# A change to a kernel

A Trainium2 kernel in raw Bass. Each change is traced through the code before it is run; then its result is given, and at the end why.

## The inputs

From the reference program:

~~~python
kernel_name = 'mk_flamingo_gated_d4_seqx_r4_d1a5c8'
~~~

The reference program's inputs, by name, type and shape:

~~~text
x: float32 [2, 1024, 256]
ctx_1024: float32 [2, 64, 256]
fside_BxS2_0: float32 [2, 64]
mask_BxSxS2_ik1: int32 [2, 1024, 64]
g_xattn: float32 [4]
g_ffn: float32 [4]
L0_xattn_Wq: float32 [256, 256]
L0_xattn_Wk: float32 [256, 256]
L0_xattn_Wv: float32 [256, 256]
L0_xattn_Wo: float32 [256, 256]
L0_ffn_Wg: float32 [8, 256]
L0_ffn_W1: float32 [8, 256, 1024]
L0_ffn_b1: float32 [8, 1024]
L0_ffn_W2: float32 [8, 1024, 256]
L0_ffn_b2: float32 [8, 256]
L1_xattn_Wq: float32 [256, 256]
L1_xattn_Wk: float32 [256, 256]
L1_xattn_Wv: float32 [256, 256]
L1_xattn_Wo: float32 [256, 256]
L1_ffn_ln1_w: float32 [256]
L1_ffn_ln2_w: float32 [256]
L1_ffn_Wq: float32 [256, 256]
L1_ffn_bq: float32 [256]
L1_ffn_Wk: float32 [256, 64]
L1_ffn_bk: float32 [64]
L1_ffn_Wv: float32 [256, 64]
L1_ffn_bv: float32 [64]
L1_ffn_qn_w: float32 [16]
L1_ffn_kn_w: float32 [16]
L1_ffn_Wg: float32 [16, 16]
L1_ffn_bg: float32 [16]
L1_ffn_Wo: float32 [256, 256]
L1_ffn_bo: float32 [256]
L1_ffn_Wr: float32 [256, 8]
L1_ffn_br: float32 [8]
L1_ffn_W1: float32 [8, 256, 1024]
L1_ffn_b1: float32 [8, 1024]
L1_ffn_W2: float32 [8, 512, 256]
L1_ffn_b2: float32 [8, 256]
L2_xattn_Wq: float32 [256, 256]
L2_xattn_bq: float32 [256]
L2_xattn_Wk: float32 [256, 256]
L2_xattn_bk: float32 [256]
L2_xattn_Wv: float32 [256, 256]
L2_xattn_bv: float32 [256]
L2_ffn_weight_q: int8 [256, 256]
L2_ffn_weight_scale: float32 [256]
L2_ffn_bias: float32 [256]
L3_xattn_ln_media_w: float32 [256]
L3_xattn_ln_media_b: float32 [256]
L3_xattn_ln_lat_w: float32 [256]
L3_xattn_ln_lat_b: float32 [256]
L3_xattn_Wq: float32 [256, 512]
L3_xattn_Wk: float32 [256, 512]
L3_xattn_Wv: float32 [256, 512]
L3_xattn_Wout: float32 [512, 256]
L3_ffn_gate_w: float32 [16, 256]
L3_ffn_w1: float32 [16, 128, 256]
L3_ffn_w2: float32 [16, 256, 128]
L3_ffn_sfc1: float32 [512, 256]
L3_ffn_sfc2: float32 [512, 256]
L3_ffn_sfc3: float32 [256, 512]
~~~

## The kernel

This version passes the check below. Parts that the changes do not touch are left out, as marked.

~~~python
from contextlib import ExitStack
import numpy as np
import concourse.bass as bass
from concourse import mybir
ALU = mybir.AluOpType
ACT = mybir.ActivationFunctionType
AX = mybir.AxisListType
F32 = mybir.dt.float32
F32R = mybir.dt.float32r
BF16 = mybir.dt.bfloat16
I32 = mybir.dt.int32
U32 = mybir.dt.uint32
I8 = mybir.dt.int8
NT = 16
# ... lines 15 to 30 left out
NSML = _layout(SML, [
# ... lines 32 to 37 left out
        self.sem, self.n = sem, 0
def settle(e, own, ins):
    own.n += 1
    ins.then_inc(own.sem, 1)
    e.wait_ge(own.sem, own.n)
def bc(ap, axis, n):
    v = ap.unsqueeze(axis)
    shape = list(v.shape)
    shape[axis] = n
    return v.broadcast_to(shape)
# ... lines 48 to 55 left out
def schedule3():
    out = []
    for u in range(138):
        now = []
        g1, g3, g2 = ([g for g in range(16) if 16 * (4 * (g // 8) + 3) + 4 * (g % 8 // 2) + 10 + g % 2 + j == u]
                      for j in (0, 2, 1))
        if 2 <= u < 130:
            now += [("turn", u - 2, 0), ("turn", u - 2, 1)]
        if 1 <= u < 129:
            now.append(("weigh", u - 1, 0))
        if u < 128:
            now.append(("score", u, 0))
        now += [("out1", g, 0) for g in g1]
        for n in range(64):
            if u in (2 * n + 5, 2 * n + 6):
                now.append(("value", n, u - 2 * n - 5))
        now += [("out3", g, 0) for g in g3]
        if 2 <= u < 130 and u % 2:
            now.append(("turn", u - 2, 2))
        now += [("out2", g, 0) for g in g2]
        if u % 4 == 3 and 2 <= (u + 5) // 4 < 32:
            now.append(("pq", (u + 5) // 4, 0))
        if u % 4 == 2 and (u + 2) // 4 < 32:
            now.append(("ctx", (u + 2) // 4, 0))
        if u < 112:
            now += [("pk", u // 16 + 1, c) for c in range(3) if u % 16 == (3, 4, 7)[c]]
            now += [("pv", u // 16 + 1, c) for c in range(3) if u % 16 == (8, 11, 12)[c]]
        out.append(now)
    return out
def banks3():
    bank, before, held = {}, {}, {}
    def take(step, b):
        bank[step], before[step] = b, held.get(b)
        held[b] = step
    for c in range(3):
        take(("pk", 0, c), c)
    for G in range(2):
        take(("pq", G, 0), 3 + G)
    for c in range(3):
        take(("pv", 0, c), c)
    n = 0
    for step in [("ctx", 0, 0)] + [s for now in schedule3() for s in now]:
        if step[0] not in ("weigh", "score", "value"):
            take(step, (4, 5, 7)[n % 3])
            n += 1
    return bank, before
def build(nc, d, out):
    with ExitStack() as ctx:
# ... lines 104 to 106 left out
        psum = ctx.enter_context(nc.psum_tensor("psum", [128, 8, 512], F32))
        def sem(name):
            return ctx.enter_context(nc.semaphore(name))
# ... lines 110 to 117 left out
        def view(off, *dims, mem=arena):
            n = int(np.prod(dims))
            v = mem[:, off:off + n]
            if len(dims) == 1:
                return v
            names = "abcdef"[:len(dims)]
            return v.rearrange(f"p ({' '.join(names)}) -> p {' '.join(names)}",
                               **{k: s for k, s in zip(names, dims)})
        def rview(off, *dims):
            return view(off, *dims, mem=rounded)
        X = view(0, NT, 256)
        XN = view(4096, NT, 256)
        oXT, oAW, oW, oR, oC = 8192, 12288, 16384, 32768, 49152
        XT = view(oXT, 2, 2048)
# ... lines 132 to 134 left out
        oCTX = oS + NSML
        ctxT = view(oCTX, 2, 128)
        oT = oCTX + 256
# ... lines 138 to 142 left out
        MS = view(oT + 176, NT)
        TG = view(oT + 192, 8)
        NBD = view(oT + 201, 1)
# ... lines 146 to 150 left out
        ident, ones = cst("ident"), cst("ones")
        xn = lambda t: XN[:, t, :]
        xs = lambda t: X[:, t, :]
# ... lines 154 to 158 left out
        s_x, s_bn, s_rs, s_xn = sem("x_tile"), sem("bn_stats"), sem("rstd"), sem("xn_tile")
        s_tp, s_xt = sem("turned"), sem("xt_cols")
        def mm(e, o, l, r, start, stop):
            return e.matmul(o, l, r, start=start, stop=stop, skip_group_check=True)
        def dve_stats(e, t, src=xs):
            settle(e, dve, e.bn_stats(ST[:, t, :], src(t)))
            e.bn_aggr(MV[:, t, :], ST[:, t, :]).then_inc(s_bn, 1)
        def pool_rstd(e, n, t, eps=1e-5, scale=1.0):
            e.wait_ge(s_bn, n)
            settle(e, pool, e.tensor_scalar(VE[:, t:t + 1], MV[:, t, 1:2], scale, eps, ALU.mult, ALU.add))
            e.tensor_tensor(RS[:, t:t + 1], VE[:, t:t + 1], cst("nhalf")[:, 0:1], ALU.pow).then_inc(s_rs, 1)
        def dve_norm(e, n, t, src=xs):
# ... lines 171 to 179 left out
        def pe_turn(e, r, i, need, src=xn):
# ... lines 181 to 245 left out
        VP = view(oR + 6144, 2, 8, 34)
# ... lines 247 to 249 left out
        SMS = [[view(oR + 7520 + 64 * b + 8 * i, 8) for i in range(3)] for b in range(2)]
        RC = view(oR + 7544, 2, 16)
        ON = view(oXT, 2, 256)
# ... lines 253 to 255 left out
        SXA = view(oR + 8192, 2, 1024)
# ... lines 257 to 263 left out
        s_kv, s_kb, s_vp, s_vz = sem("kv_prod"), sem("kb_ready"), sem("vp_ready"), sem("vp_blank")
        s_qp, s_q = sem("q_prod"), sem("q_ready")
        s_sc, s_mx, s_sb, s_ex = sem("scores"), sem("maxima"), sem("shifted"), sem("exps")
        s_vs, s_te, s_ea, s_ed = sem("v_scaled"), sem("e_turned"), sem("e_kept_a"), sem("e_kept_d")
        s_pv, s_on, s_to, s_ot, s_wo = sem("values"), sem("o_normed"), sem("o_turned"), sem("o_kept"), sem("o_prod")
# ... lines 269 to 388 left out
        def pe_weigh0(e, p):
# ... lines 390 to 394 left out
            for c in range(2):
                for i in range(2):
                    q = 2 * (p % 4) + i
                    rows = slice(32 * (q % 4), 32 * (q % 4) + 32)
# ... lines 399 to 408 left out
        def act_weigh0(e, n):
            b, q = n // 8, n % 8
            e.wait_ge(s_mx, n + 1)
            e.activation(ETS[b][:, q, :].rearrange("p (a n) -> p a n", a=2), scores0(n), ACT.Exp,
                         bias=SMS[b][0][:, q:q + 1], accum_out=SMS[b][1][:, q:q + 1]).then_inc(s_ex, 1)
# ... lines 414 to 535 left out
        def dve_xattn(e, L):
# ... lines 537 to 540 left out
            for i in range(NT + 5):
# ... lines 542 to 544 left out
                if 0 <= t < NT:
                    bk = 2 * (t % 2)
                    sv = SXA[:, t % 2, :].rearrange("p (h l) -> p h l", h=16)
# ... lines 548 to 573 left out
        def pool_xattn(e, L):
            pool_heads(e, L)
            lag = 5 if L == 1 else 3
            for i in range(1, NT + lag):
                t = i - 1
                if t < NT:
                    sv = SXA[:, t % 2, :].rearrange("p (h l) -> p h l", h=16)
# ... lines 581 to 776 left out
        def act_rows(e, x):
            for j in range(3):
                src, hi, lo = rows_parts(j)
                e.wait_ge(s_tu, 3 * x + j + 1)
                act_hi(e, hi, src, s_xpa)
        def dve_rows(e, x):
            for j in range(3):
                src, hi, lo = rows_parts(j)
                e.wait_ge(s_xpa, 3 * x + j + 1)
                dve_lo(e, lo, src, hi, s_xpd)
        def act_ffn0(e):
# ... lines 788 to 799 left out
            for x in range(8):
                for f in range(8):
# ... lines 802 to 805 left out
                    e.activation(hf.rearrange("p (c n) -> p c n", c=2), psum[:, bk:bk + 2, 0:270], ACT.Gelu,
                                 bias=sml("b1c")[:, 8 * x + f:8 * x + f + 1]).then_inc(s_gelu, 1)
# ... lines 808 to 1023 left out
        def pe_qk_turn(e, t):
            bq, bk, pq, pk = turned1(t)
# ... lines 1026 to 1034 left out
        def turned1(t):
            bq, bk = 2 + 2 * (t % 2), 6 + t % 2
            pq = psum[0:96, bq:bq + 2, :].rearrange("p a n -> p (a n)").bitcast(BF16).rearrange("p (h n) -> p h n", h=16)
            pk = psum[0:96, bk, 0:256].bitcast(BF16).rearrange("p (h n) -> p h n", h=4)
# ... lines 1039 to 1068 left out
        def pe_ffn1(e):
# ... lines 1070 to 1114 left out
            def turn(j):
# ... lines 1116 to 1173 left out
        def act_ffn1(e):
# ... lines 1175 to 1208 left out
            for u in range(len(UNITS) + 8):
                if u < len(UNITS):
                    b, j, qc, kt = UNITS[u]
                    n = 512 * (qc + 1) - max(512 * qc, 128 * kt)
                    for h in range(2):
# ... lines 1214 to 1217 left out
                        e.activation(PT[:, u % 3, 2 * h:2 * h + 2, 0:n], psum[:, bk:bk + 2, 0:n], ACT.Exp,
                                     bias=NBD[:, 0:1]).then_inc(s_ae, 1)
# ... lines 1220 to 1223 left out
            for t in range(NT):
# ... lines 1225 to 1227 left out
                e.activation(view(o + 12288 + 256 * (t % 2), 256), xn(t), ACT.Square,
                             accum_out=MS[:, t:t + 1]).then_inc(s_sm, 1)
# ... lines 1230 to 1233 left out
            def keep(j):
# ... lines 1235 to 1237 left out
                for k in range(2):
                    m = e.activation(f1_XGT[:, j % 2, k, :], psum[:, 0, 128 * k:128 * k + 128], ACT.Copy,
                                     scale=sml("ln2c")[:, k:k + 1])
# ... lines 1241 to 1448 left out
        m_CN = view(oW + 14848, 256)
# ... lines 1450 to 1470 left out
        def dve_mid(e):
# ... lines 1472 to 1487 left out
            for i in range(NT + 8):
# ... lines 1489 to 1515 left out
                if 0 <= t < NT:
                    pv = psum[:, 4, 0:272].rearrange("p (q n) -> p q n", q=8)
# ... lines 1518 to 1520 left out
                    e.tensor_tensor(m_ON[:, t % 2, :].rearrange("p (q h c) -> p q h c", q=8, h=2),
                                    pv[:, :, 0:32].rearrange("p q (h c) -> p q h c", h=2), bc(rc, 3, 16),
                                    ALU.mult).then_inc(s_on, 1)
                    e.wait_ge(s_on, PVB[2] + t + 1)
                    e.scalar_tensor_tensor(out=xs(t), in0=m_ON[:, t % 2, :], scalar=TG[:, 2:3], in1=xs(t), op0=ALU.mult,
                                           op1=ALU.add).then_inc(s_x, 1)
                    e.wait_ge(s_x, 64 + after2(t))
                    dve_stats(e, t)
                t = i
                if t < NT:
# ... lines 1531 to 1535 left out
                    e.tensor_scalar(MX[:, t % 2, :], MX[:, t % 2, :], NEG * 1e-10, None, ALU.max).then_inc(s_mx, 1)
        def pool_mid(e):
# ... lines 1538 to 1543 left out
            pool_rstd(e, 65, 15)
            pool_heads(e, 2)
            for t in range(4, NT + 4):
                if t < NT:
                    if t >= 8:
                        e.wait_ge(s_x, 48 + t - 7)
                    pool_gather(e, yb1, f1_SLI, t, m_G[:, t % 8, :], t % 8)
                pool_rstd(e, 65 + t - 3, t - 4)
            for i in range(NT + 7):
                t = i - 6
                if 0 <= t < NT:
                    pool_rstd(e, 81 + after8(t), t, 1e-10, 1.0 + 1e-5)
# ... lines 1556 to 1560 left out
                if 0 <= t < NT:
                    pool_rstd(e, 81 + after2(t), t)
                t = i
                if t < NT:
                    sv = SXA[:, t % 2, :].rearrange("p (h l) -> p h l", h=16)
                    e.wait_ge(s_mx, 32 + t + 1)
                    e.tensor_tensor(sv, sv, bc(MX[:, t % 2, :], 2, 64), ALU.subtract).then_inc(s_sb, 1)
        def pe_turn6(e, i):
            pt = psum[:, 7, :].rearrange("p (t k q) -> p t k q", t=2, k=2)
            e.wait_ge(s_xn, 81 + after8(2 * i + 1))
            if i:
                e.wait_ge(s_xt, 48 + i)
            for t in range(2):
                for k in range(2):
                    m = e.transpose(pt[:, t, k, :], xn(2 * i + t)[:, 128 * k:128 * k + 128], ident)
            m.then_inc(s_tp, 1)
        def act_turn6(e, i):
            pt = psum[:, 7, :].rearrange("p (t k q) -> p t k q", t=2, k=2)
            ov = XT[:, :, 256 * i:256 * i + 256].rearrange("p k (t q) -> p t k q", t=2)
            e.wait_ge(s_tp, 48 + i + 1)
            for k in range(2):
                m = e.activation(ov[:, :, k, :], pt[:, :, k, :], ACT.Identity, bias=sml("lbc")[:, k:k + 1],
                                 scale=sml("lwc")[:, k:k + 1])
            m.then_inc(s_xt, 1)
        def pe_mid(e):
# ... lines 1586 to 1588 left out
            e.wait_ge(s_xt, 48)
            for i in range(NT + 9):
                t = i
                if t < NT:
                    e.wait_ge(s_scp, t) if t else e.wait_ge(s_vp, 3)
                    for k in range(2):
                        mm(e, psum[:, k, :], qT[:, k, 128 * t:128 * t + 128], KB[:, k, t // 8, :], True, False)
                        m = mm(e, psum[:, k, :].rearrange("p (h l) -> p h l", h=8), idb, bc(m_AM[:, t, :], 1, 8), False, True)
                    m.then_inc(s_sc, 1)
# ... lines 1598 to 1606 left out
                if 0 <= t < NT:
                    e.wait_ge(s_ex, 32 + t + 1)
                    if t:
                        e.wait_ge(s_ea, 16 + t)
                    for q in range(8):
                        m = e.transpose(psum[:, 2 + q // 4, 128 * (q % 4):128 * (q % 4) + 128],
                                        EXA[:, t % 2, 128 * q:128 * q + 128], ident)
                    m.then_inc(s_te, 1)
                t = i - 3
                if 0 <= t < NT:
                    e.wait_ge(s_ea, 16 + t + 1)
                    if t:
                        e.wait_ge(s_on, PVB[2] + t)
                    for q in range(8):
                        m = mm(e, psum[:, 4, 34 * q:34 * q + 34], EV[:, t % 2, q, :], VP[:, t // 8, q, :], True, True)
                    m.then_inc(s_pv, 1)
# ... lines 1623 to 1633 left out
        def act_mid(e):
            act_heads(e, 2)
            e.wait_ge(s_mk, 2)
            for i in range(NT + 9):
                t = i
                if t < NT:
                    e.wait_ge(s_sc, 32 + t + 1)
                    if t >= 2:
                        e.wait_ge(s_ex, 32 + t - 1)
                    e.activation(SXA[:, t % 2, :], psum[:, 0:2, :].rearrange("p a n -> p (a n)"), ACT.Copy).then_inc(s_scp, 1)
                t = i - 1
                if 0 <= t < NT:
                    e.wait_ge(s_sb, 16 + t + 1)
                    if t >= 2:
                        e.wait_ge(s_te, 32 + t - 1)
                    e.activation(EXA[:, t % 2, :], SXA[:, t % 2, :], ACT.Exp).then_inc(s_ex, 1)
                t = i - 2
                if 0 <= t < NT:
                    e.wait_ge(s_te, 32 + t + 1)
                    if t >= 2:
                        e.wait_ge(s_pv, PVB[2] + t - 1)
                    e.activation(EV[:, t % 2].rearrange("p q n -> p (q n)"), psum[:, 2:4, :].rearrange("p a n -> p (a n)"),
                                 ACT.Copy).then_inc(s_ea, 1)
                t = i - 4
                if 0 <= t < NT:
                    e.wait_ge(s_q1, t + 1)
                    if t >= 3:
                        e.wait_ge(s_qtu, t - 2)
                    e.activation(m_QH[:, t % 3, :], m_Q1[:, t % 3, :], ACT.Identity, bias=NMAG).then_inc(s_qh, 1)
                    e.wait_ge(s_qtu, t + 1)
                    if t >= 3:
                        e.wait_ge(s_qm, t - 2)
                    e.activation(m_QTT[:, t % 3].rearrange("p k n -> p (k n)"), psum[:, 5, 0:128].bitcast(BF16),
                                 ACT.Copy).then_inc(s_qk, 1)
# ... lines 1668 to 1948 stand in the diff
            e.wait_ge(s_xn, 65)
            for k in range(2):
                m = e.transpose(psum[:, 5, 128 * k:128 * k + 128], x3_CN[:, 128 * k:128 * k + 128], ident)
            m.then_inc(s_tp, 1)
# ... lines 1953 to 1960 stand in the diff
                m = e.activation(x3_CT[:, k, :], psum[:, 5, 128 * k:128 * k + 128], ACT.Identity,
# ... lines 1962 to 1991 stand in the diff
        f3_w = o + 8192
        f3_Lg, f3_W12 = view(f3_w + 3200, NT, 16), view(f3_w + 3456, 2, NT)
        f3_GW = view(oT + 378, 16)
        f3_SLOT, f3_SLI = view(f3_w + 3488, 32), view(f3_w + 3520, 32).bitcast(U32)
        f3_S1 = view(f3_w + 3600, 2, 512)
        f3_q = f3_w + 4624
        f3_XG, f3_XGT, f3_H = view(f3_q, 4, 256), view(f3_q + 1024, 3, 2, 128), view(f3_q + 1792, 2, 128)
        f3_HTT, f3_Y, f3_SGM = view(f3_q + 2048, 2, 128), view(f3_q + 2304, 3, 256), view(f3_q + 3072, 2, 128)
        f3_G = view(oW + 4096, 8, 256)
        s_sg, s_hs = sem("shared_gate"), sem("shared_h")
        RIN3, ROUT3 = (320, 304, 0, 0), (416, 384, 208)
        def sp_ffn3(e):
            def load(j):
                if j >= 4:
                    e.wait_ge(s_bt, 23 + j - 3)
                e.dma_start(f3_XG[:, j % 4, :], xb3[128 * j:128 * j + 128, :]).then_inc(s_rin[j % 4], 16)
            e.wait_ge(s_sct[2], 16 * 32)
            for j in range(4):
                load(j)
# ... lines 2011 to 2017 left out
        def pe_shared(e, c):
            for f in range(4):
                n = 4 * c + f
                b1 = 2 * (n % 2) + 2
                e.wait_ge(s_xt, 57 + 2 * c + 2)
                if n >= 2:
                    e.wait_ge(s_hs, n - 1)
                for i, w in enumerate((f3_F1, f3_F2)):
                    for k in range(2):
                        m = mm(e, psum[:, b1 + i, :], w[:, k, 128 * f:128 * f + 128], XT[:, k, 512 * c:512 * c + 512],
# ... lines 2028 to 2042 left out
        def dve_shared(e, c):
            for f in range(4):
                n = 4 * c + f
                sv, b1 = f3_S1[:, n % 2, :], 2 * (n % 2) + 2
                e.wait_ge(s_sg, n + 1)
                settle(e, dve, e.tensor_tensor(sv, psum[:, b1, :], sv, ALU.mult))
                e.wait_ge(s_up, 64 + 2 * n + 2)
                e.tensor_tensor(f3_HS[:, f, 512 * c:512 * c + 512], psum[:, b1 + 1, :], sv, ALU.mult).then_inc(s_hs, 1)
            for t in range(4 * c, 4 * c + 4):
                e.wait_ge(s_dn, 40 + t + 1)
                e.scalar_tensor_tensor(out=xs(t), in0=psum[:, 6 + t % 2, 0:256], scalar=TG[:, 7:8], in1=xs(t), op0=ALU.mult,
                                       op1=ALU.add).then_inc(s_yd, 1)
        def pe_ffn3(e):
# ... lines 2056 to 2062 left out
            def turn(j):
# ... lines 2064 to 2066 left out
                for k in range(2):
                    m = e.transpose(psum[:, j % 2, 128 * k:128 * k + 128], f3_XG[:, j % 4, 128 * k:128 * k + 128], ident)
# ... lines 2069 to 2078 left out
            def lift(j):
# ... lines 2080 to 2082 left out
                e.transpose(psum[:, 4 + j % 2, 0:128], f3_H[:, j % 2, :], ident).then_inc(s_bl, 1)
# ... lines 2084 to 2090 left out
            turn(0)
            turn(1)
            e.wait_ge(s_wm, 192)
            for j in range(NB3 + 2):
                if j < NB3:
                    up(j)
                if j + 2 < NB3:
                    turn(j + 2)
# ... lines 2099 to 2107 left out
        def act_ffn3(e):
# ... lines 2109 to 2111 left out
            e.activation(f3_GW, f3_GW, ACT.Exp).then_inc(s_ge, 1)
            for c in range(2):
                act_shared(e, c)
            def keep(j):
# ... lines 2116 to 2118 left out
                e.activation(f3_XGT[:, j % 3, :, :].rearrange("p k n -> p (k n)"), psum[:, j % 2, 0:256],
                             ACT.Copy).then_inc(s_bx, 1)
# ... lines 2121 to 2210 left out
        def _(e):
# ... lines 2212 to 2226 left out
        def _(e):
# ... lines 2228 to 2242 left out
        def _(e):
# ... lines 2244 to 2258 left out
        def _(e):
# ... lines 2260 to 2274 left out
        def _(e):
# ... lines 2276 to 2311 left out
def lay_out(i):
    f = lambda n: np.asarray(i[n])
    tok = lambda a: np.ascontiguousarray(a.reshape(16, 128, -1).transpose(1, 0, 2))
    rows = lambda a, k: np.ascontiguousarray(a.reshape(k, 128, -1).transpose(1, 0, 2))
    a = {"cst": constants(), "x": tok(f("x"))}
    ctx = f("ctx_1024").reshape(128, 256)
# ... lines 2318 to 2393 left out
~~~

## The check

Each version is built for the chip and then run in the instruction-level simulator with its race detector on. The run must end, and the outputs must be finite and agree with the reference within bounds. A version can fail by a data race, a semaphore race, a deadlock, NaN or inf, wrong values, a read of memory that it has not written, or a refusal by the build. The simulator fills memory that was never written with NaN and refuses most reads of bytes that still belong to an earlier tile.

## Change 1, to the kernel above

~~~diff
--- before.py
+++ after.py
@@ -1668,281 +1668,219 @@
                 if i >= 9 and i % 2:
                     act_turn6(e, (i - 9) // 2)
         x3_WQ, x3_WK, x3_WV = view(oW, 2, 512), view(oW + 1024, 2, 512), view(oW + 2048, 2, 512)
-        x3_WO = view(oW + 3072, 4, 256)
-        x3_KS, x3_VS = rview(o, 2, 2, 1088), rview(o + 4352, 2, 18, 128)
-        x3_OE, x3_P, x3_CN = view(o + 8960, 4, 1024), view(o + 13056, 3, 1088), m_CN
-        x3_QS = [rview(a, 2, 2, 256) for a in (oAW, oAW + 1024)]
-        x3_PT = [rview(oW + 4096 + 4096 * i, 2, 8, 256) for i in range(3)]
-        x3_PC = [rview(4096 + 512 + 512 * i, 2, 1, 256) for i in range(3)]
-        x3_CS, x3_CT, x3_LO = view(4096, 2, 256), view(oCTX, 2, 128), view(4096 + 3328, 2, 256)
-        x3_ON, x3_OTT = view(oAW + 2048, 2, 512), view(oAW + 3072, 4, 128)
-        x3_MXC = view(oAW + 3584, 128)
-        x3_NM, x3_SM, x3_SC = (view(oAW + 3584 + 128 * i, NT, 8) for i in range(1, 4))
-        N8 = view(oT + 200, 1)
-        STEPS3 = schedule3()
-        BANK3, BEFORE3 = banks3()
-        KV3 = [("pk", 0, c) for c in range(3)] + [("pv", 0, c) for c in range(3)] \
-            + [s for now in STEPS3 for s in now if s[0] in ("pk", "pv")]
-        KV3_AT = {s: n + 1 for n, s in enumerate(KV3)}
-        KV3_KEPT = {s: sum(2 if x[0] == "pk" else 1 for x in KV3[:n + 1]) for n, s in enumerate(KV3)}
-        s_kvh, s_kvl, s_ql, s_qc = sem("kv_high"), sem("kv_low"), sem("q_low_part"), sem("q_doubled")
-        s_cx, s_cm, s_cs = sem("ctx_scores"), sem("ctx_maxima"), sem("ctx_kept")
-        s_lo, s_oe, s_to1 = sem("value_low"), sem("value_sum"), sem("oe_turned")
-        def unit3(u):
-            c, h, t = u // 4 % 4, u // 2 % 2, u % 2
-            return u // 64, u // 16 % 4, c, 2 * (u // 16 % 4) + h, 2 * c + t
-        def turn3_at(u, g):
-            return 5 * (u // 2) + (2 * (u % 2) + g if g < 2 else 4) + 1
-        def kv3_src(pr, c):
-            b = pr // 4
-            return XT[:, :, 1024 * b + 512 * c:1024 * b + 512 * c + 512] if c < 2 else x3_CT[:, :, 64 * b:64 * b + 64]
-        def k3_parts(pr, c, a):
-            n = 512 if c < 2 else 64
-            return [x3_KS[64 * i:64 * i + 64, pr % 2, a, 512 * c:512 * c + n] for i in (a, 1 - a)]
-        def v3_parts(pr, c):
-            rows, n = (128, 8) if c < 2 else (64, 2)
-            w = x3_VS[0:rows, pr % 2, 8 * c:8 * c + n, :]
-            src = psum[0:rows, BANK3["pv", pr, c], 0:64 * n].rearrange("p (x d) -> p x d", d=64)
-            return src, w[:, :, 0:64], w[:, :, 64:128]
-        def q3_first(G, part, a):
-            return x3_QS[G % 2][64 * a:64 * a + 64, part, a, :]
-        def q3_second(G, part, a):
-            return x3_QS[G % 2][64 * (1 - a):64 * (1 - a) + 64, part, a, :]
-        def turn3_dst(u, g):
-            n, t = divmod(u, 2)
-            if g < 2:
-                return (psum[:, BANK3["turn", u, g], :].rearrange("p (i n) -> p i n", n=128),
-                        x3_PT[n % 3][:, :, 4 * g:4 * g + 4, 128 * t:128 * t + 128])
-            return psum[0:64, BANK3["turn", u, g], 0:256], x3_PC[n % 3][0:64, :, 0, :]
-        def places3(u):
-            b, p, c, h, t = unit3(u)
-            bk = 2 * (u % 2)
-            sv = psum[:, bk:bk + 2, :].rearrange("p a n -> p (a n)")
-            return 8 * b + t, h, sv, x3_NM[:, 8 * b + t, h:h + 1]
-        def value3_at(n):
-            b, p, c, h, _ = unit3(2 * n)
-            return b, p, c, h, x3_OE[64 * (n % 2):64 * (n % 2) + 64, p, 256 * c:256 * c + 256], x3_LO[0:64, n % 2, :]
-        def pe_bank3(e, step):
-            s = BEFORE3[step]
-            if s is None:
+        x3_WO, x3_CN, x3_CT = view(oW + 3072, 4, 256), m_CN, view(oCTX, 2, 128)
+        x3_OE = view(4096, 4, 1024)
+        x3_QF, x3_QR = view(oAW, 3, 512), rview(oAW + 1536, 3, 512)
+        x3_MR, x3_ONE = rview(oAW + 3072, 512), rview(oAW + 3584, 128)
+        x3_KF, x3_KR, x3_VF = view(o, 2, 1088), rview(o + 2176, 2, 1088), view(o + 4352, 2, 9, 128)
+        x3_P, x3_AC = view(o + 6656, 4, 2, 512), view(o + 10752, 2, 2, 512)
+        x3_SM, x3_RC = view(o + 12800, 512), view(o + 13312, 512)
+        x3_MX, x3_M1, x3_NM = view(o + 13824, 4, 2, 3), view(o + 13848, 4, 2), view(o + 13856, 4, 65)
+        s_mi, s_mo = sem("side_made"), sem("side_kept")
+        s_am, s_ar = sem("rough_scores"), sem("rough_maxima")
+        s_pa, s_oc = sem("keys_summed"), sem("values_kept")
+        FIRST3 = [("k", 0, 0), ("k", 0, 1), ("k", 0, 2), ("q", 0, 0), ("v", 0, 0), ("v", 0, 1), ("v", 0, 2), ("q", 1, 0),
+                  ("m", 0, 0)]
+        def side3(G, j):
+            n = G // 2
+            if j == 1 and G:
+                return ("s", G - 1, 0)
+            if j == 2 and G + 2 < 16:
+                return ("q", G + 2, 0)
+            if 3 <= j <= 5 and n + 1 < 8:
+                return ("v" if G % 2 else "k", n + 1, j - 3)
+            if 6 <= j <= 7 and G >= 7 and (G - 1) // 2 % 4 == 3:
+                return ("o", G - 1, j - 6)
+            if j == 8 and G + 1 < 16:
+                return ("m", G + 1, 0)
+            return None
+        SIDE3 = FIRST3 + [side3(G, j) for G in range(16) for j in range(9) if side3(G, j)] + [("s", 15, 0), ("o", 15, 0),
+                                                                                               ("o", 15, 1)]
+        SIDE3_AT = {s: i for i, s in enumerate(SIDE3)}
+        SIDE3_KEPT = {s: sum({"k": 2, "q": 2, "o": 0}.get(x[0], 1) for x in SIDE3[:i + 1]) for i, s in enumerate(SIDE3)}
+        def block3(G):
+            return G // 8, G // 2 % 4, G % 2
+        def tiles3(G, i):
+            t = 8 * (G // 8) + 4 * (G % 2) + 2 * i
+            return t, t + 1
+        def side_bank3(s):
+            i = SIDE3_AT[s]
+            return i if i < 8 else 7
+        def pe_side3(e, s):
+            kind, a, c = s
+            i, bk = SIDE3_AT[s], side_bank3(s)
+            if i >= 8:
+                was = SIDE3[i - 1]
+                e.wait_ge(s_x, 96 + SIDE_OUT3[was]) if was[0] == "o" else e.wait_ge(s_mo, SIDE3_KEPT[was])
+            if kind == "k":
+                b, p, n = a // 4, a % 4, 512 if c < 2 else 64
+                src = XT[:, :, 1024 * b + 512 * c:1024 * b + 512 * c + 512] if c < 2 else x3_CT[:, :, 64 * b:64 * b + 64]
+                for k in range(2):
+                    m = mm(e, psum[:, bk, 0:n], x3_WK[:, k, 128 * p:128 * p + 128], src[:, k, :], k == 0, k == 1)
+            elif kind == "v":
+                b, p, rows = a // 4, a % 4, 128 if c < 2 else 64
+                src = XT[:, :, 1024 * b + 512 * c:1024 * b + 512 * c + 512] if c < 2 else x3_CT[:, :, 64 * b:64 * b + 64]
+                for x in range(4 if c < 2 else 1):
+                    for k in range(2):
+                        m = mm(e, psum[0:rows, bk, 128 * x:128 * x + 128], src[:, k, rows * x:rows * x + rows],
+                               x3_WV[:, k, 128 * p:128 * p + 128], k == 0, k == 1)
+            elif kind == "q":
+                b, p, h = block3(a)
+                for k in range(2):
+                    m = mm(e, psum[:, bk, :], x3_WQ[:, k, 128 * p:128 * p + 128],
+                           XT[:, k, 1024 * b + 512 * h:1024 * b + 512 * h + 512], k == 0, k == 1)
+            elif kind == "m":
+                e.wait_ge(s_mx, 48 + a + 1)
+                for t in range(4):
+                    m = mm(e, psum[0:65, bk, 128 * t:128 * t + 128], x3_NM[:, t, :], ident, True, True)
+            elif kind == "s":
+                e.wait_ge(s_pa, 8 * a + 8)
+                for x in range(2):
+                    m = mm(e, psum[64 * x:64 * x + 64, bk, :], ones[:, 0:64], x3_AC[:, a % 2, x, :], True, True)
+            else:
+                e.wait_ge(s_on, 40 + a + 1)
+                for y, t in enumerate(tiles3(a, c)):
+                    for p in range(4):
+                        m = mm(e, psum[:, bk, 256 * y:256 * y + 256], x3_OE[:, p, 128 * (t % 8):128 * (t % 8) + 128],
+                               x3_WO[:, p, :], p == 0, p == 3)
+            m.then_inc(s_mi, 1)
+        SIDE_OUT3 = {("o", G, i): tiles3(G, i)[1] + 1 for G in (6, 7, 14, 15) for i in range(2)}
+        def act_side3(e, s):
+            kind, a, c = s
+            if kind == "o":
                 return
-            k, i, j = s
-            if k in ("pk", "pv"):
-                e.wait_ge(s_kvl, KV3_KEPT[s])
-            elif k == "pq":
-                e.wait_ge(s_ql, 2 * i + 2)
-            elif k == "ctx":
-                e.wait_ge(s_cs, i + 1)
-            elif k == "turn":
-                e.wait_ge(s_ed, 16 + turn3_at(i, j))
-            elif k == "out1":
-                e.wait_ge(s_on, 40 + i + 1)
-            elif k == "out2":
-                e.wait_ge(s_ot, 16 + i + 1)
+            bk = side_bank3(s)
+            e.wait_ge(s_mi, SIDE3_AT[s] + 1)
+            if kind == "k":
+                n = 512 if c < 2 else 64
+                e.activation(x3_KF[:, a % 2, 512 * c:512 * c + n], psum[:, bk, 0:n], ACT.Copy).then_inc(s_mo, 1)
+            elif kind == "v":
+                if c < 2:
+                    m = e.activation(x3_VF[:, a % 2, 4 * c:4 * c + 4, :].rearrange("p x n -> p (x n)"), psum[:, bk, :],
+                                     ACT.Copy)
+                else:
+                    m = e.activation(x3_VF[0:64, a % 2, 8, :], psum[0:64, bk, 0:128], ACT.Copy)
+                m.then_inc(s_mo, 1)
+            elif kind == "q":
+                e.activation(x3_QF[:, a % 3, :], psum[:, bk, :], ACT.Copy).then_inc(s_mo, 1)
+            elif kind == "m":
+                e.activation(x3_MR[0:65, :], psum[0:65, bk, :], ACT.Copy).then_inc(s_mo, 1)
             else:
-                e.wait_ge(s_x, 96 + i + 1)
-        def pe_step3(e, step):
-            kind, i, j = step
-            bk = BANK3.get(step)
-            if bk is not None:
-                pe_bank3(e, step)
-            if kind == "pk":
-                src, n = kv3_src(i, j), 512 if j < 2 else 64
-                for k in range(2):
-                    m = mm(e, psum[:, bk, 0:n], x3_WK[:, k, 128 * (i % 4):128 * (i % 4) + 128], src[:, k, :], k == 0, k == 1)
-                m.then_inc(s_kv, 1)
-            elif kind == "pv":
-                src, rows = kv3_src(i, j), 128 if j < 2 else 64
-                for a in range(4 if j < 2 else 1):
-                    for k in range(2):
-                        m = mm(e, psum[0:rows, bk, 128 * a:128 * a + 128], src[:, k, rows * a:rows * a + rows],
-                               x3_WV[:, k, 128 * (i % 4):128 * (i % 4) + 128], k == 0, k == 1)
-                m.then_inc(s_kv, 1)
-            elif kind == "pq":
-                b, p, c, _, _ = unit3(4 * i)
-                for k in range(2):
-                    m = mm(e, psum[:, bk, 0:256], x3_WQ[:, k, 128 * p:128 * p + 128],
-                           XT[:, k, 1024 * b + 256 * c:1024 * b + 256 * c + 256], k == 0, k == 1)
-                m.then_inc(s_qp, 1)
-            elif kind == "ctx":
-                e.wait_ge(s_qc, 4 * i + 4)
-                e.wait_ge(s_kvl, KV3_KEPT["pk", i // 4, 2])
-                for a in range(4):
-                    for part in range(2):
-                        m = mm(e, psum[:, bk, 64 * a:64 * a + 64],
-                               x3_QS[i % 2][:, part, a // 2, 128 * (a % 2):128 * (a % 2) + 128],
-                               x3_KS[:, i // 4 % 2, a // 2, 1024:1088], part == 0, part == 1)
-                m.then_inc(s_cx, 1)
-            elif kind == "score":
-                t, a, b0 = i % 2, i // 2 % 2, 2 * (i % 2)
-                e.wait_ge(s_qc, 4 * (i // 4) + 4)
-                e.wait_ge(s_kvl, KV3_KEPT["pk", i // 16, 1])
-                if i >= 2:
-                    e.wait_ge(s_ex, 48 + 2 * i - 3)
-                elif i == 0:
-                    e.wait_ge(s_kvl, KV3_KEPT["pv", 0, 1])
+                if a:
+                    e.wait_ge(s_on, 40 + a)
+                e.activation(x3_SM, psum[:, bk, :], ACT.Copy).then_inc(s_mo, 1)
+        def dve_side3(e, s):
+            kind, a, c = s
+            if kind in "vms":
+                return
+            bk = side_bank3(s)
+            e.wait_ge(s_mi, SIDE3_AT[s] + 1)
+            if kind == "k":
+                n = 512 if c < 2 else 64
+                e.tensor_copy(x3_KR[:, a % 2, 512 * c:512 * c + n], psum[:, bk, 0:n]).then_inc(s_mo, 1)
+            elif kind == "q":
+                e.tensor_copy(x3_QR[:, a % 3, :], psum[:, bk, :]).then_inc(s_mo, 1)
+            else:
+                for y, t in enumerate(tiles3(a, c)):
+                    e.scalar_tensor_tensor(out=xs(t), in0=psum[:, bk, 256 * y:256 * y + 256], scalar=TG[:, 3:4], in1=xs(t),
+                                           op0=ALU.mult, op1=ALU.add).then_inc(s_x, 1)
+                for t in tiles3(a, c):
+                    e.wait_ge(s_x, 96 + t + 1)
+                    dve_stats(e, t)
+        def rough3(G, i):
+            return (2, 3) if G == 0 and i % 2 else (5, 6)
+        def pe_rough3(e, G, i):
+            n, bk = G // 2, rough3(G, i)
+            if G:
+                e.wait_ge(s_ar, 2 * (9 * G + i) if i or G > 1 else 18)
+            elif i >= 2:
+                e.wait_ge(s_ar, 2 * i - 2)
+            for a in range(2):
+                r = slice(64 * a, 64 * a + 64)
+                if i == 0:
+                    for t in range(4):
+                        m = mm(e, psum[:, bk[a], 64 * t:64 * t + 64], x3_QR[r, G % 3, 128 * t:128 * t + 128],
+                               x3_KR[r, n % 2, 1024:1088], True, True)
                 else:
-                    e.wait_ge(s_kvl, KV3_KEPT["pv", 0, 2])
-                for part in range(2):
-                    for c in range(2):
-                        m = mm(e, psum[:, b0 + c, :], x3_QS[i // 4 % 2][:, part, a, 128 * t:128 * t + 128],
-                               x3_KS[:, i // 16 % 2, a, 512 * c:512 * c + 512], part == 0, part == 1)
-                m.then_inc(s_sc, 1)
-            elif kind == "turn":
-                e.wait_ge(s_ex, 48 + 2 * i + 2)
-                if j < 2:
-                    for a in range(4):
-                        m = e.transpose(psum[:, bk, 128 * a:128 * a + 128],
-                                        x3_P[:, i % 3, 512 * j + 128 * a:512 * j + 128 * a + 128], ident)
+                    t, c = (i - 1) // 2, (i - 1) % 2
+                    m = mm(e, psum[:, bk[a], :], x3_QR[r, G % 3, 128 * t:128 * t + 128],
+                           x3_KR[r, n % 2, 512 * c:512 * c + 512], True, True)
+                m.then_inc(s_am, 1)
+        def dve_rough3(e, G, i):
+            bk = rough3(G, i)
+            for a in range(2):
+                e.wait_ge(s_am, 2 * (9 * G + i) + a + 1)
+                if i == 0:
+                    m = e.tensor_reduce(x3_MX[:, :, a, 2], psum[:, bk[a], 0:256].rearrange("p (t l) -> p t l", t=4), AX.X,
+                                        ALU.max)
                 else:
-                    for a in range(2):
-                        m = e.transpose(psum[0:64, bk, 128 * a:128 * a + 128], x3_P[:, (i - 1 + a) % 3, 1024:1088], ident)
-                m.then_inc(s_te, 1)
-            elif kind == "value":
-                e.wait_ge(s_ed, 16 + turn3_at(2 * i + 1, 2))
-                e.wait_ge(s_kvl, KV3_KEPT["pv", i // 8, 2])
-                if i and j == 0:
-                    e.wait_ge(s_oe, i)
-                for a in (range(5) if j == 0 else range(5, 9)):
-                    w = x3_PT[i % 3][:, :, a, :] if a < 8 else x3_PC[i % 3][0:64, :, 0, :]
-                    for part in range(2):
-                        m = mm(e, psum[:, 6, 0:256], x3_VS[0:128 if a < 8 else 64, i // 8 % 2, 2 * a + i % 2, :], w[:, part, :],
-                               (a, part) == (0, 0), (a, part) == (8, 1))
-                if j:
-                    m.then_inc(s_pv, 1)
-            elif kind == "out1":
-                e.wait_ge(s_oe, 32 * (i // 8) + 24 + 2 * (i % 8 // 2) + 2)
-                for k in range(4):
-                    m = e.transpose(psum[:, bk, 128 * k:128 * k + 128],
-                                    x3_OE[:, k, 128 * (i % 8):128 * (i % 8) + 128], ident)
-                m.then_inc(s_to1, 1)
-            elif kind == "out2":
-                e.wait_ge(s_on, 40 + i + 1)
-                for k in range(4):
-                    m = e.transpose(psum[:, bk, 128 * k:128 * k + 128], x3_ON[:, i % 2, 128 * k:128 * k + 128], ident)
-                m.then_inc(s_to, 1)
-            elif kind == "out3":
-                e.wait_ge(s_ot, 16 + i + 1)
-                for k in range(4):
-                    m = mm(e, psum[:, bk, 0:256], x3_OTT[:, k, :], x3_WO[:, k, :], k == 0, k == 3)
-                m.then_inc(s_wo, 1)
-        def act_step3(e, step):
-            kind, i, j = step
-            bk = BANK3.get(step)
-            if kind == "pk":
-                n = 512 if j < 2 else 64
-                e.wait_ge(s_kv, 6 + KV3_AT[step])
-                for a in range(2):
-                    e.activation(k3_parts(i, j, a)[0], psum[64 * a:64 * a + 64, bk, 0:n], ACT.Copy).then_inc(s_kvh, 1)
-            elif kind == "pv":
-                src, hi, lo = v3_parts(i, j)
-                e.wait_ge(s_kv, 6 + KV3_AT[step])
-                e.activation(hi, src, ACT.Copy).then_inc(s_kvh, 1)
-            elif kind == "pq":
-                e.wait_ge(s_qp, 24 + i + 1)
-                for a in range(2):
-                    e.activation(q3_first(i, 0, a), psum[64 * a:64 * a + 64, bk, 0:256], ACT.Copy).then_inc(s_q, 1)
-            elif kind == "ctx":
-                e.wait_ge(s_cx, i + 1)
-                e.wait_ge(s_cm, i + 1)
-                if i >= 2:
-                    e.wait_ge(s_ex, 48 + 8 * (i - 1))
-                e.activation(x3_CS[:, i % 2, :], psum[:, bk, 0:256], ACT.Copy).then_inc(s_cs, 1)
-            elif kind == "weigh":
-                g, h, sv, nm = places3(i)
-                e.wait_ge(s_mx, 48 + i + 1)
-                if i >= 3:
-                    e.wait_ge(s_te, 48 + 5 * ((i - 3) // 2 + 1))
-                e.activation(x3_P[:, i % 3, 0:1024], sv, ACT.Exp, bias=nm, scale=0.125,
-                             accum_out=x3_SM[:, g, h:h + 1]).then_inc(s_ex, 1)
-                e.wait_ge(s_cs, i // 4 + 1)
-                e.activation(x3_P[:, i % 3, 1024:1088], x3_CS[:, i // 4 % 2, 64 * (i % 4):64 * (i % 4) + 64], ACT.Exp,
-                             bias=nm, scale=0.125, accum_out=x3_SC[:, g, h:h + 1]).then_inc(s_ex, 1)
-            elif kind == "turn":
-                src, dst = turn3_dst(i, j)
-                e.wait_ge(s_te, 48 + turn3_at(i, j))
-                e.activation(dst[:, 0], src, ACT.Copy).then_inc(s_ea, 1)
-            elif kind == "value" and j:
-                b, p, c, h, hi, lo = value3_at(i)
-                e.wait_ge(s_pv, 40 + i + 1)
-                if i >= 2:
-                    e.wait_ge(s_oe, i - 1)
-                e.activation(lo, psum[64:128, 6, 0:256], ACT.Copy).then_inc(s_lo, 1)
-            elif kind == "out2":
-                e.wait_ge(s_to, 16 + i + 1)
-                if i:
-                    e.wait_ge(s_wo, 32 + i)
-                e.activation(x3_OTT.rearrange("p k n -> p (k n)"), psum[:, bk, :], ACT.Copy).then_inc(s_ot, 1)
-        def dve_low3(e, dst, src, hi, sig):
-            e.scalar_tensor_tensor(out=dst, in0=src, scalar=1.0, in1=hi, op0=ALU.mult, op1=ALU.subtract).then_inc(sig, 1)
-        def dve_step3(e, step):
-            kind, i, j = step
-            bk = BANK3.get(step)
-            if kind == "pk":
-                n = 512 if j < 2 else 64
-                for a in range(2):
-                    hi, lo = k3_parts(i, j, a)
-                    e.wait_ge(s_kvh, KV3_KEPT[step] - 1 + a)
-                    dve_low3(e, lo, psum[64 * a:64 * a + 64, bk, 0:n], hi, s_kvl)
-            elif kind == "pv":
-                src, hi, lo = v3_parts(i, j)
-                e.wait_ge(s_kvh, KV3_KEPT[step])
-                dve_low3(e, lo, src, hi, s_kvl)
-            elif kind == "pq":
-                for a in range(2):
-                    e.wait_ge(s_q, 24 + 2 * i + a + 1)
-                    dve_low3(e, q3_first(i, 1, a), psum[64 * a:64 * a + 64, bk, 0:256], q3_first(i, 0, a), s_ql)
-            elif kind == "ctx":
-                e.wait_ge(s_cx, i + 1)
-                e.tensor_reduce(x3_MXC[:, 4 * i:4 * i + 4], psum[:, bk, 0:256].rearrange("p (h l) -> p h l", h=4), AX.X,
-                                ALU.max).then_inc(s_cm, 1)
-            elif kind == "score":
-                g, h, sv, nm = places3(i)
-                e.wait_ge(s_sc, 48 + i + 1)
-                settle(e, dve, e.tensor_reduce(nm, sv, AX.X, ALU.max))
-                e.wait_ge(s_cm, i // 4 + 1)
-                e.scalar_tensor_tensor(out=nm, in0=nm, scalar=x3_MXC[:, i:i + 1], in1=N8, op0=ALU.max,
-                                       op1=ALU.mult).then_inc(s_mx, 1)
-            elif kind == "turn":
-                src, dst = turn3_dst(i, j)
-                e.wait_ge(s_ea, 32 + turn3_at(i, j))
-                dve_low3(e, dst[:, 1], src, dst[:, 0], s_ed)
-            elif kind == "value" and j:
-                b, p, c, h, hi, lo = value3_at(i)
-                e.wait_ge(s_lo, i + 1)
-                if b:
-                    e.wait_ge(s_to1, 2 * c + 2)
-                e.tensor_tensor(hi, psum[0:64, 6, 0:256], lo, ALU.add).then_inc(s_oe, 1)
-                if h == 7:
-                    g = slice(8 * b + 2 * c, 8 * b + 2 * c + 2)
-                    e.wait_ge(s_ex, 48 + 4 * i + 4)
-                    settle(e, dve, e.tensor_tensor(x3_SM[:, g, :], x3_SM[:, g, :], x3_SC[:, g, :], ALU.add))
-                    settle(e, dve, e.reciprocal(x3_SM[:, g, :], x3_SM[:, g, :]))
-            elif kind == "out1":
-                e.wait_ge(s_to1, i + 1)
-                if i >= 2:
-                    e.wait_ge(s_to, 16 + i - 1)
-                e.tensor_tensor(x3_ON[:, i % 2, :].rearrange("p (h c) -> p h c", h=8),
-                                psum[:, bk, :].rearrange("p (h c) -> p h c", h=8), bc(x3_SM[:, i, :], 2, 64),
-                                ALU.mult).then_inc(s_on, 1)
-            elif kind == "out3":
-                e.wait_ge(s_wo, 32 + i + 1)
-                e.scalar_tensor_tensor(out=xs(i), in0=psum[:, bk, 0:256], scalar=TG[:, 3:4], in1=xs(i), op0=ALU.mult,
-                                       op1=ALU.add).then_inc(s_x, 1)
-                e.wait_ge(s_x, 96 + i + 1)
-                dve_stats(e, i)
-        def steps3():
-            for c in range(3):
-                yield ("pk", 0, c)
-            for G in range(2):
-                yield ("pq", G, 0)
-            for c in range(3):
-                yield ("pv", 0, c)
-            yield ("ctx", 0, 0)
-            for now in STEPS3:
-                yield from now
+                    m = e.tensor_reduce(x3_MX[:, (i - 1) // 2, a, (i - 1) % 2:(i - 1) % 2 + 1], psum[:, bk[a], :], AX.X,
+                                        ALU.max)
+                m.then_inc(s_ar, 1)
+        def dve_maxima3(e, G):
+            e.wait_ge(s_ar, 18 * G + 18)
+            settle(e, dve, e.tensor_reduce(x3_M1, x3_MX, AX.X, ALU.max))
+            e.tensor_scalar(x3_NM[:, :, 0:65:64], x3_M1, -1.0, None, ALU.mult).then_inc(s_mx, 1)
+        def pe_scores3(e, G, j):
+            n, g, rows = G // 2, 9 * G + j, 128 if j < 8 else 64
+            if g >= 2:
+                e.wait_ge(s_ex, 48 + g - 1)
+            for a in range(2):
+                r = slice(64 * a, 64 * a + 64)
+                mm(e, psum[0:rows, 2 * (g % 2) + a, :], x3_KF[r, n % 2, 128 * j:128 * j + rows], x3_QF[r, G % 3, :], True, False)
+            if j == 0:
+                e.wait_ge(s_mo, SIDE3_KEPT["m", G, 0])
+            for a in range(2):
+                m = mm(e, psum[0:rows, 2 * (g % 2) + a, :], x3_ONE[64 * a:64 * a + 1, 0:rows], x3_MR[64 * a:64 * a + 1, :],
+                       False, True)
+            m.then_inc(s_sc, 1)
+        def pe_values3(e, G, j):
+            n, g, rows = G // 2, 9 * G + j, 128 if j < 8 else 64
+            e.wait_ge(s_ex, 48 + g + 1)
+            if j == 0 and G:
+                e.wait_ge(s_oc, G)
+            for a in range(2):
+                m = mm(e, psum[64 * a:64 * a + 64, 4, :], x3_VF[0:rows, n % 2, j, 64 * a:64 * a + 64], x3_P[0:rows, g % 4, a, :],
+                       j == 0, j == 8)
+            m.then_inc(s_pv, 1)
+        def act_weigh3(e, G, j):
+            g, rows = 9 * G + j, 128 if j < 8 else 64
+            e.wait_ge(s_sc, 48 + g + 1)
+            if g >= 4:
+                e.wait_ge(s_pv, 40 + g - 3)
+                e.wait_ge(s_pa, 8 * ((g - 4) // 9) + max((g - 4) % 9, 1))
+            bk = 2 * (g % 2)
+            e.activation(x3_P[0:rows, g % 4].rearrange("p a n -> p (a n)"),
+                         psum[0:rows, bk:bk + 2, :].rearrange("p a n -> p (a n)"), ACT.Exp, scale=0.125).then_inc(s_ex, 1)
+        def act_values3(e, G):
+            b, p, h = block3(G)
+            e.wait_ge(s_pv, 40 + 9 * G + 9)
+            e.activation(x3_OE[:, p, 512 * h:512 * h + 512], psum[:, 4, :], ACT.Copy).then_inc(s_oc, 1)
+        def dve_divide3(e, G, i):
+            b, p, h = block3(G)
+            if i == 0:
+                e.wait_ge(s_mo, SIDE3_KEPT["s", G, 0])
+            m = e.reciprocal(x3_RC[:, 128 * i:128 * i + 128], x3_SM[:, 128 * i:128 * i + 128])
+            if i == 3:
+                settle(e, dve, m)
+                e.wait_ge(s_oc, G + 1)
+                ov = x3_OE[:, p, 512 * h:512 * h + 512]
+                e.tensor_tensor(ov, ov, x3_RC, ALU.mult).then_inc(s_on, 1)
+        def pool_sum3(e, G, j):
+            g, rows = 9 * G + j, 128 if j < 8 else 64
+            ac = x3_AC[0:rows, G % 2]
+            e.wait_ge(s_ex, 48 + g + 1)
+            if j == 1:
+                if G >= 2:
+                    e.wait_ge(s_mi, SIDE3_AT["s", G - 2, 0] + 1)
+                m = e.tensor_tensor(ac, x3_P[:, (g - 1) % 4], x3_P[:, g % 4], ALU.add)
+            else:
+                e.wait_ge(s_pa, 8 * G + j - 1)
+                m = e.tensor_tensor(ac, ac, x3_P[0:rows, g % 4], ALU.add)
+            m.then_inc(s_pa, 1)
         def sp_xattn3(e):
-            e.wait_ge(s_pv, 40 + 64)
+            e.wait_ge(s_xt, 57)
+            e.wait_ge(s_x, 96)
             e.dma_start(view(oW + 12288, 3072), d["w3b"][:, 8192:8192 + 3072]).then_inc(s_w3, 16)
             e.dma_start(view(oW + 4096, 8192), d["w3b"][:, 0:8192]).then_inc(s_wm, 16)
         def pe_xattn3(e):
@@ -1953,8 +1891,27 @@
             e.wait_ge(s_w3, 16)
             e.wait_ge(s_x, 96)
             e.wait_ge(s_xt, 57)
-            for step in steps3():
-                pe_step3(e, step)
+            for s in FIRST3[:8]:
+                pe_side3(e, s)
+            e.wait_ge(s_mo, SIDE3_KEPT[FIRST3[7]])
+            for i in range(9):
+                pe_rough3(e, 0, i)
+            pe_side3(e, FIRST3[8])
+            for G in range(16):
+                for j in range(9):
+                    pe_scores3(e, G, j)
+                    if G + 1 < 16:
+                        pe_rough3(e, G + 1, j)
+                    if j >= 2:
+                        pe_values3(e, G, j - 2)
+                    elif G:
+                        pe_values3(e, G - 1, j + 7)
+                    if side3(G, j):
+                        pe_side3(e, side3(G, j))
+            pe_values3(e, 15, 7)
+            pe_values3(e, 15, 8)
+            for s in SIDE3[-3:]:
+                pe_side3(e, s)
         def act_xattn3(e):
             e.wait_ge(s_tp, 57)
             for k in range(2):
@@ -1962,30 +1919,53 @@
                                  bias=sml("mbc")[:, k:k + 1], scale=sml("mwc")[:, k:k + 1])
             m.then_inc(s_xt, 1)
             e.wait_ge(s_x, 96)
-            for step in steps3():
-                act_step3(e, step)
+            for s in FIRST3:
+                act_side3(e, s)
+            for G in range(16):
+                for j in range(9):
+                    act_weigh3(e, G, j)
+                    if j == 1 and G:
+                        act_values3(e, G - 1)
+                    if side3(G, j):
+                        act_side3(e, side3(G, j))
+            act_values3(e, 15)
+            act_side3(e, SIDE3[-3])
         def dve_xattn3(e):
             e.wait_ge(s_xt, 57)
-            for step in steps3():
-                dve_step3(e, step)
+            e.wait_ge(s_x, 96)
+            e.memset(x3_NM, 0.0)
+            e.tensor_copy(x3_ONE, ones)
+            for s in FIRST3[:8]:
+                dve_side3(e, s)
+            for i in range(9):
+                dve_rough3(e, 0, i)
+            dve_maxima3(e, 0)
+            for G in range(16):
+                for j in range(9):
+                    if G + 1 < 16:
+                        dve_rough3(e, G + 1, j)
+                    if 2 <= j <= 5 and G:
+                        dve_divide3(e, G - 1, j - 2)
+                    if side3(G, j):
+                        dve_side3(e, side3(G, j))
+                if G + 1 < 16:
+                    dve_maxima3(e, G + 1)
+            for i in range(4):
+                dve_divide3(e, 15, i)
+            for s in SIDE3[-2:]:
+                dve_side3(e, s)
         def pool_xattn3(e):
-            settle(e, pool, e.memset(N8, -0.125))
             e.wait_ge(s_x, 96)
-            copies = 0
-            for kind, i, j in steps3():
-                if kind == "pq":
-                    copies = 4 * i + 4
-                    for a in range(2):
-                        e.wait_ge(s_q, 24 + 2 * i + a + 1)
-                        e.tensor_copy(q3_second(i, 0, a), q3_first(i, 0, a)).then_inc(s_qc, 1)
-                        e.wait_ge(s_ql, 2 * i + a + 1)
-                        e.tensor_copy(q3_second(i, 1, a), q3_first(i, 1, a)).then_inc(s_qc, 1)
-                elif kind == "out1" and i >= 2:
-                    e.wait_ge(s_qc, copies)
-                    pool_rstd(e, 113 + i - 1, i - 2)
-                    e.wait_ge(s_rs, 113 + i - 1)
-            for t in (14, 15):
-                pool_rstd(e, 113 + t + 1, t)
+            for G in range(16):
+                for j in range(1, 9):
+                    pool_sum3(e, G, j)
+                if G in (7, 8, 15):
+                    for i in range(2):
+                        for t in tiles3(G - 1, i):
+                            pool_rstd(e, 113 + t + 1, t)
+            for i in range(2):
+                for t in tiles3(15, i):
+                    pool_rstd(e, 113 + t + 1, t)
         f3_W1, f3_W2 = view(oW + 4096, 16, 2, 128), view(oW + 8192, 16, 256)
         f3_F1, f3_F2, f3_F3 = view(oW + 12288, 2, 512), view(oW + 13312, 2, 512), view(oW + 14336, 4, 256)
         f3_HS = view(o, 4, 2048)
~~~

### Trace

1. Hunks in order.
 - Definitions: `x3_OE` moves to 4096. New `x3_QF/QR/MR/ONE` in oAW, and `x3_KF/KR/VF/P/AC/SM/RC/MX/M1/NM` from `o`. New semaphores `s_mi, s_mo, s_am, s_ar, s_pa, s_oc`.
 - The step schedule is replaced by side work (banks 0-7 for the first eight, then bank 7), rough maxima (banks 5,6 and, for G=0, also 2,3), scores (0-3) and values (4).
 - `sp_xattn3`: the wait on `s_pv` 104 becomes `s_xt` 57 and `s_x` 96.
 - The PE, ACT, DVE and Pool loops are rewritten for 16 blocks of 9 key tiles.

2. Space. oAW: QF 0-1536, QR to 3072, MR to 3584, ONE to 3712, below 4096. From `o`: KF to 2176, KR to 4352, VF to 6656, P to 10752, AC to 12800, SM to 13312, RC to 13824, MX to 13848, M1 to 13856, NM to 14116. The old `x3_P` ended at 16320. There is no overlap.

3. Are all bytes written before they are read? VF tile 8 is written on rows 0:64 and read with `rows` = 64. NM is cleared by `e.memset(x3_NM, 0.0)` before columns 0 and 64 are set. MR rows 0:65 come from a 65-row matmul, and rows 0 and 64 are read. The j=8 sum uses only `[0:64]`. Closed.

4. Do the rough banks recycle correctly? G=0 uses (5,6), (2,3), (5,6), and so on; at i=2 the wait is `2 * i - 2` = 2, which is both maxima of i=0. From G=1, `2 * (9 * G + i)` is every earlier maximum. Score g=1 overwrites banks 2,3 only after PE's `SIDE3_KEPT["m", 0, 0]` wait at g=0, which follows `s_mx` and so all 18 maxima. Closed.

5. The P ring. `act_weigh3` at g=4 waits for `s_pv` 41 and `s_pa` 1, so value 0 and the first Pool sum are finished. At g=13 (reusing tile 9, G=1, j=0) it waits for `s_pv` 50 and `s_pa` 9. The last, g=143, reuses 139 (G=15, j=4): `s_pv` 180 and `s_pa` 124. All three match the producers' counts.

6. Does `x3_OE` lose data between batches? Output 6 is issued by PE at G=7, j=6 and 7. `act_values3` for G=8 overwrites the same columns after `s_pv` 121, raised by a PE matmul issued at G=9, j=1. The Trainium skill's TensorE page states that matmuls complete in program order, so the old read is over.

7. Does the order deadlock? At G=7: PE issues value (6,8), then side s6; ACT waits for `s_pv` 103, keeps the values, then keeps s6; DVE divides at j=2..5 and raises `s_on` to 47; PE's output at j=6 waits for 47. Pool's sum for G=6 needs only exps already issued. No cycle appears. `s_x` runs 97 to 112 in tile order 0..15, matching `SIDE_OUT3` and Pool's `113 + t + 1`.

8. Side work: who reads each bank? Take ("k",0,0), bank 0, index 0. PE raises `s_mi` to 1. ACT runs `e.wait_ge(s_mi, SIDE3_AT[s] + 1)` and then `e.activation(x3_KF[...], psum[:, bk, 0:n], ACT.Copy)`. DVE runs the same wait on 1 and then `e.tensor_copy(x3_KR[...], psum[:, bk, 0:n])`. Both read bank 0, partitions 0-127, columns 0-511. Is there an order between the two engines?

9. Looking for that order: ACT's branch for `k` has no further wait, and its `s_mo` increment is not awaited by DVE before its copy. DVE's branch likewise has none. Before the loops, both wait for `s_x` 96 and `s_xt` 57 (ACT raises the latter itself), which says nothing about these reads. `s_mo` is awaited only by PE and by later DVE and ACT work. So nothing orders the pair, and the same increment releases both.

10. Is a read beside a read harmless? The Trainium skill's PSUM page says two different engines on one bank and quadrant at once collide, ScalarE read against VectorE read included, with wrong data read. The replaced code respected this. For `pk` DVE waited for `s_kvh`, raised by ACT. For `pq` it waited for `s_q`. For `ctx`, ACT waited for `s_cm`, DVE's maximum, although ACT's copy needed no result of it. The removed block therefore took away three orderings, and the new code restores none.

11. How often? Every `k` side (24) and every `q` side (16) has the pair, on banks 0-3 and 7. The `v`, `m` and `s` sides are read by ACT alone, the `o` sides by DVE alone, and values by ACT alone. The first eight sides use separate banks, so PE's next write is not itself the problem.

12. The earlier weight DMA. `sp_xattn3` now starts after `s_xt` 57 and raises `s_w3` again. PE's `e.wait_ge(s_w3, 16)` stands after its transposes, with no edge to SP. Formerly `s_pv` 104 came after that wait. Can the second DMA's increments help meet 16? That turns on whether the first load is known to have landed; its issue and any other wait are in left-out lines. It is a second, possible fault of the semaphore kind.

13. Operand rules. GpSimd touches only SBUF. The stepped slice `0:65:64` gives two columns, matching M1's 4 by 2. The mixed group (plain fp32 scores, then rounded `x3_ONE` times `x3_MR`) keeps one type within each matmul. The shape of `ones` is in a left-out line. A rounded maximum subtracts equally from all keys of a query, so the softmax is unchanged.

14. Weighing. Slot counts, memory and progress hold up. The certain absence of order is between ACT and DVE on the bank of ("k",0,0), met right after the first side matmul. The `s_w3` doubt depends on unseen lines and on a DMA landing later. The forecast is a PSUM bank conflict reported as a race, with a semaphore race as the next most likely.

Verdict before the run: it fails with a data race (chance of passing: 22 in 100).

### Result

The version failed with a data race.

~~~text
PsumBankConflict: PSUM bank conflict (core 0): Activation READ(psum) and the earlier DVE READ(psum) both use PSUM bank 0, partitions 0-31, and nothing orders them: the earlier instruction is DVE instruction #1452 and engine Activation is only synchronized with DVE instructions through #1449.
Prior Instruction I-19028 : DVE TensorCopy wait:S[side_made]>=1 out=[dt.float32r@rounded_set+34944:[[53200, 128], [1, 512]]] in=[dt.float32@psum_set:[[4096, 128], [1, 512]]]  update:S[side_kept]++1
Current Instruction I-14577 : ACT Activation wait:S[side_made]>=1 out=[dt.float32@arena_set+32768:[[53200, 128], [1, 512]]] in=[dt.float32@psum_set:[[4096, 128], [1, 512]], 0, 1, 0] func=ActivationFunctionType.Copy  update:S[side_kept]++1
~~~

## Trying a fix

Steps 8 to 11 found this. ACT's copy I-14577 and DVE's I-19028 both wait only for `side_made` 1 and read bank 0 of ("k", 0, 0); DVE #1452 lies beyond Activation's #1449. Every `k` and `q` side needs a handoff with its own count. Step 12's doubt about `s_w3` is closed too.

~~~diff
--- before.py
+++ after.py
@@ -1677,5 +1677,5 @@
         x3_SM, x3_RC = view(o + 12800, 512), view(o + 13312, 512)
         x3_MX, x3_M1, x3_NM = view(o + 13824, 4, 2, 3), view(o + 13848, 4, 2), view(o + 13856, 4, 65)
-        s_mi, s_mo = sem("side_made"), sem("side_kept")
+        s_mi, s_mo, s_mh = sem("side_made"), sem("side_kept"), sem("side_first_read")
         s_am, s_ar = sem("rough_scores"), sem("rough_maxima")
         s_pa, s_oc = sem("keys_summed"), sem("values_kept")
@@ -1698,5 +1698,6 @@
                                                                                                ("o", 15, 1)]
         SIDE3_AT = {s: i for i, s in enumerate(SIDE3)}
-        SIDE3_KEPT = {s: sum({"k": 2, "q": 2, "o": 0}.get(x[0], 1) for x in SIDE3[:i + 1]) for i, s in enumerate(SIDE3)}
+        SIDE3_KEPT = {s: sum(x[0] != "o" for x in SIDE3[:i + 1]) for i, s in enumerate(SIDE3)}
+        SIDE3_BOTH = {s: sum(x[0] in "kq" for x in SIDE3[:i + 1]) for i, s in enumerate(SIDE3)}
         def block3(G):
             return G // 8, G // 2 % 4, G % 2
@@ -1754,5 +1755,5 @@
             if kind == "k":
                 n = 512 if c < 2 else 64
-                e.activation(x3_KF[:, a % 2, 512 * c:512 * c + n], psum[:, bk, 0:n], ACT.Copy).then_inc(s_mo, 1)
+                e.activation(x3_KF[:, a % 2, 512 * c:512 * c + n], psum[:, bk, 0:n], ACT.Copy).then_inc(s_mh, 1)
             elif kind == "v":
                 if c < 2:
@@ -1763,5 +1764,5 @@
                 m.then_inc(s_mo, 1)
             elif kind == "q":
-                e.activation(x3_QF[:, a % 3, :], psum[:, bk, :], ACT.Copy).then_inc(s_mo, 1)
+                e.activation(x3_QF[:, a % 3, :], psum[:, bk, :], ACT.Copy).then_inc(s_mh, 1)
             elif kind == "m":
                 e.activation(x3_MR[0:65, :], psum[0:65, bk, :], ACT.Copy).then_inc(s_mo, 1)
@@ -1776,4 +1777,6 @@
             bk = side_bank3(s)
             e.wait_ge(s_mi, SIDE3_AT[s] + 1)
+            if kind in "kq":
+                e.wait_ge(s_mh, SIDE3_BOTH[s])
             if kind == "k":
                 n = 512 if c < 2 else 64
@@ -1880,4 +1883,5 @@
             m.then_inc(s_pa, 1)
         def sp_xattn3(e):
+            e.wait_ge(s_w3, 16)
             e.wait_ge(s_xt, 57)
             e.wait_ge(s_x, 96)
~~~

ACT alone raises `s_mh`, so its count names one copy, and DVE reads after it. DVE's `s_mo` increment then covers both reads; `SIDE3_KEPT` falls to one per side, 8 after the first eight. ACT never waits for a DVE copy of the same side, so no cycle appears. SP now issues the second `s_w3` load after the first has landed. The main risk is a fault in left-out lines or wrong values that the first stop hid. Chance of passing: 72 in 100.

The patched version passed the check.

The run confirms that the handoff cures the conflict on the `k` and `q` sides; the patched version was not run on a chip. It gives up the overlap of the two reads. "`SIDE3_KEPT` falls to one per side" is false for `o`, which adds 0. The `s_w3` wait was not tested alone, and its need rests on left-out lines, so step 12's doubt is not shown to have been a fault.

## Why change 1 failed

The deciding rule is on the Trainium skill's PSUM page: two different engines may not be in one bank and quadrant at once, reads included. Before the change DVE's `pk` step waited for `s_kvh` and its `pq` step for `s_q`, both raised by ACT's copies.

A run on a chip is at risk: the page measured ScalarE-read with VectorE-read raising the error, mostly with wrong data, when the two overlap. Here one matmul's increment releases both. This kernel was not run on one.

The trace in hindsight. The forecast was right, and steps 8 to 10 decided it.

Step 9: "both wait for `s_x` 96 and `s_xt` 57" is false for ACT, whose printed waits are `s_tp` 57 and `s_x` 96. "by later DVE and ACT work" is false too: no printed ACT line waits for `s_mo`.

Step 10: "three orderings" is false. Seven removed kinds ordered ACT and DVE on a bank: `pk`, `pv`, `pq`, `ctx`, `turn`, `value` (whose two reads lay in different quadrants of bank 6), and `weigh`, which waited for `s_mx` after DVE's maximum of the same score banks.

Step 7: "Pool's sum for G=6 needs only exps already issued" leaves out Pool's wait at j=1 for `s_mi` of the side ("s", 4, 0). PE issues that side at G=5, so no cycle follows.

Step 12 rested on left-out lines. An increment ordered after those that a wait counted is safe, and that is what SP's added wait supplies if the first 16 are the first load's. Step 13 left the shape of `ones` open.

To carry over. When a rewrite makes ScalarE and VectorE both read the same quadrant of one PSUM bank, check that a wait, direct or through other engines, puts one read after the other's completion; a shared wait on the producing matmul does not order two reads.
